# Attention score units on three PSUM banks, with V, norm transposes, Q/K, max transposes and later-key sums sharing one bank

A Trainium2 kernel in raw Bass, reviewed for correctness before it was run.

## The reference

~~~python
import numpy as np
import jax
import jax.numpy as jnp
def _softmax(x, axis=-1):
    return jax.nn.softmax(x, axis=axis)
def _gelu(x):
    return jax.nn.gelu(x, approximate=True)
def _silu(x):
    return jax.nn.silu(x)
def _sigmoid(x):
    return jax.nn.sigmoid(x)
def _layernorm(x, axis=-1, eps=1e-05):
    m = jnp.mean(x, axis=axis, keepdims=True)
    v = jnp.var(x, axis=axis, keepdims=True)
    return (x - m) / jnp.sqrt(v + eps)
def _scatter_add(tgt, idx, src, axis=0):
    return tgt.at[idx].add(src)
def _segment_sum(src, seg, n):
    return jax.ops.segment_sum(src, seg, n)
kernel_name = 'mk_seq_preln_d2_jaxref_r8_522aa0'
def setup_inputs(seed: int=0):
    np.random.seed(seed)
    _w = jnp.asarray
    def _L0_attn_setup():
        import jax, jax.numpy as jnp
        import numpy as np
        import math
        B, N, D, H = (1, 512, 128, 16)
        HS = D // H
        NEG_INF = -10000.0
        key = jax.random.key(seed)
        k1, k2, k3, k4, k5 = jax.random.split(key, 5)
        return {'encodings': jax.random.normal(k1, (B, N, D), dtype=jnp.float32), 'attn_W': jax.random.normal(k2, (D, 3 * D), dtype=jnp.float32) * 0.02, 'attn_b': jax.random.normal(k3, (3 * D,), dtype=jnp.float32) * 0.02, 'out_W': jax.random.normal(k4, (D, D), dtype=jnp.float32) * 0.02, 'out_b': jax.random.normal(k5, (D,), dtype=jnp.float32) * 0.02}
    _L0_attn_in = _L0_attn_setup()
    def _L0_ffn_setup():
        import jax, jax.numpy as jnp
        import numpy as np
        B, T, D, H, E = (4, 256, 128, 256, 8)
        TOP_K = int(E * 0.25)
        key = jax.random.key(seed)
        ks = jax.random.split(key, 6)
        x = jax.random.normal(ks[0], (B, T, D), dtype=jnp.float32)
        gate = jax.random.normal(ks[1], (D, E), dtype=jnp.float32)
        W1 = jax.random.normal(ks[2], (E, D, H), dtype=jnp.float32) * D ** (-0.5)
        b1 = jnp.zeros((E, H), dtype=jnp.float32)
        W2 = jax.random.normal(ks[3], (E, H, D), dtype=jnp.float32) * H ** (-0.5)
        b2 = jnp.zeros((E, D), dtype=jnp.float32)
        return {'x': x, 'gate': gate, 'W1': W1, 'b1': b1, 'W2': W2, 'b2': b2}
    _L0_ffn_in = _L0_ffn_setup()
    def _L1_attn_setup():
        import jax, jax.numpy as jnp
        import numpy as np
        B, S, D, H = (2, 256, 128, 16)
        HD = D // H
        key = jax.random.key(seed)
        k0, k1, k2 = jax.random.split(key, 3)
        return {'x': jax.random.normal(k0, (B, S, D), jnp.float32), 'qkv_w': jax.random.normal(k1, (D, 3 * D), jnp.float32) / np.sqrt(D).astype(np.float32), 'qkv_b': jnp.zeros((3 * D,), jnp.float32), 'out_w': jax.random.normal(k2, (D, D), jnp.float32) / np.sqrt(D).astype(np.float32), 'out_b': jnp.zeros((D,), jnp.float32)}
    _L1_attn_in = _L1_attn_setup()
    def _L1_ffn_setup():
        import jax, jax.numpy as jnp
        import numpy as np
        NUM_EXPERTS = 8
        TOP_K = 2
        key = jax.random.key(seed)
        ks = jax.random.split(key, 5)
        B, L, E, H, N = (2, 256, 128, 256, NUM_EXPERTS)
        return {'x': jax.random.normal(ks[0], (B, L, E), dtype=jnp.float32), 'gate_kernel': jax.random.normal(ks[1], (E, N), dtype=jnp.float32) / np.sqrt(E), 'w0_kernel': jax.random.normal(ks[2], (N, E, H), dtype=jnp.float32) / np.sqrt(E), 'w1_kernel': jax.random.normal(ks[3], (N, E, H), dtype=jnp.float32) / np.sqrt(E), 'wo_kernel': jax.random.normal(ks[4], (N, H, E), dtype=jnp.float32) / np.sqrt(H)}
    _L1_ffn_in = _L1_ffn_setup()
    _d = {'L0_attn_encodings': _L0_attn_in['encodings'], 'L0_attn_attn_W': _L0_attn_in['attn_W'], 'L0_attn_attn_b': _L0_attn_in['attn_b'], 'L0_attn_out_W': _L0_attn_in['out_W'], 'L0_attn_out_b': _L0_attn_in['out_b'], 'L0_ffn_gate': _L0_ffn_in['gate'], 'L0_ffn_W1': _L0_ffn_in['W1'], 'L0_ffn_b1': _L0_ffn_in['b1'], 'L0_ffn_W2': _L0_ffn_in['W2'], 'L0_ffn_b2': _L0_ffn_in['b2'], 'L1_attn_qkv_w': _L1_attn_in['qkv_w'], 'L1_attn_qkv_b': _L1_attn_in['qkv_b'], 'L1_attn_out_w': _L1_attn_in['out_w'], 'L1_attn_out_b': _L1_attn_in['out_b'], 'L1_ffn_gate_kernel': _L1_ffn_in['gate_kernel'], 'L1_ffn_w0_kernel': _L1_ffn_in['w0_kernel'], 'L1_ffn_w1_kernel': _L1_ffn_in['w1_kernel'], 'L1_ffn_wo_kernel': _L1_ffn_in['wo_kernel']}
    _x0 = _d['L0_attn_encodings']
    _d['L0_attn_encodings'] = jax.random.normal(jax.random.fold_in(jax.random.key(seed), 1), (32, 256, 128), dtype=_x0.dtype)
    del _x0
    return _d
def reference(L0_attn_encodings, L0_attn_attn_W, L0_attn_attn_b, L0_attn_out_W, L0_attn_out_b, L0_ffn_gate, L0_ffn_W1, L0_ffn_b1, L0_ffn_W2, L0_ffn_b2, L1_attn_qkv_w, L1_attn_qkv_b, L1_attn_out_w, L1_attn_out_b, L1_ffn_gate_kernel, L1_ffn_w0_kernel, L1_ffn_w1_kernel, L1_ffn_wo_kernel):
    def _L0_attn_ref(encodings, attn_W, attn_b, out_W, out_b):
        import jax, jax.numpy as jnp
        import numpy as np
        import math
        B, N, D, H = (1, 512, 128, 16)
        HS = D // H
        NEG_INF = -10000.0
        b, n, d = encodings.shape
        qkv = encodings @ attn_W + attn_b
        qkv = qkv.reshape(b, n, H, 3 * HS).transpose(0, 2, 1, 3)
        q, k, v = jnp.split(qkv, 3, axis=-1)
        scores = jnp.einsum('bhki,bhqi->bhkq', k, q) / math.sqrt(HS)
        mask = jnp.arange(n)[:, None] <= jnp.arange(n)[None, :]
        scores = jnp.where(mask, scores, jnp.float32(NEG_INF))
        prob = jax.nn.softmax(scores, axis=2)
        combined = jnp.einsum('bhkq,bhkl->bhql', prob, v)
        out = combined.transpose(0, 2, 1, 3).reshape(b, n, d)
        return out @ out_W + out_b
    def _L0_ffn_ref(x, gate, W1, b1, W2, b2):
        import jax, jax.numpy as jnp
        import numpy as np
        B, T, D, H, E = (4, 256, 128, 256, 8)
        TOP_K = int(E * 0.25)
        raw_gate = jax.nn.softmax(jnp.einsum('btd,de->bte', x, gate), axis=-1)
        topk_scores, topk_idx = jax.lax.top_k(raw_gate, TOP_K)
        mask = jax.nn.one_hot(topk_idx, E, dtype=raw_gate.dtype).sum(axis=-2)
        gate_topk = mask * raw_gate
        gate_topk = gate_topk / jnp.maximum(gate_topk.sum(axis=-1, keepdims=True), 1e-12)
        h = jax.nn.relu(jnp.einsum('btd,edh->beth', x, W1) + b1[None, :, None, :])
        expert_out = jnp.einsum('beth,ehd->betd', h, W2) + b2[None, :, None, :]
        out = jnp.einsum('bte,betd->btd', gate_topk, expert_out)
        return out
    def _L1_attn_ref(x, qkv_w, qkv_b, out_w, out_b):
        import jax, jax.numpy as jnp
        import numpy as np
        B, S, D, H = (2, 256, 128, 16)
        HD = D // H
        b, s, d = x.shape
        h, hd = (H, d // H)
        scale = 1.0 / np.sqrt(hd).astype(np.float32)
        qkv = (x @ qkv_w + qkv_b).reshape(b, s, 3, h, hd)
        q, k, v = (qkv[:, :, 0], qkv[:, :, 1], qkv[:, :, 2])
        logits = jnp.einsum('bqhd,bkhd->bhqk', q, k)
        causal_mask = jnp.triu(jnp.ones((s, s), bool), 1)
        logits = jnp.where(causal_mask, -jnp.inf, logits) * scale
        att = jax.nn.softmax(logits, axis=-1)
        out = jnp.einsum('bhqk,bkhd->bqhd', att, v).reshape(b, s, d)
        return out @ out_w + out_b
    def _L1_ffn_ref(x, gate_kernel, w0_kernel, w1_kernel, wo_kernel):
        import jax, jax.numpy as jnp
        import numpy as np
        NUM_EXPERTS = 8
        TOP_K = 2
        B, L, E = x.shape
        gate_logits = jnp.einsum('ble,en->bln', x, gate_kernel)
        top_k_weights, top_k_indices = jax.lax.top_k(gate_logits, TOP_K)
        softmax_probs = jax.nn.softmax(top_k_weights.astype(jnp.float32), axis=-1)
        weights = jnp.zeros_like(gate_logits)
        b_idx = jnp.arange(B)[:, None, None]
        l_idx = jnp.arange(L)[:, None]
        weights = weights.at[b_idx, l_idx, top_k_indices].set(softmax_probs)
        layer_w0 = jnp.einsum('ble,neh->blnh', x, w0_kernel)
        layer_w1 = jnp.einsum('ble,neh->blnh', x, w1_kernel)
        layer_mult = jax.nn.silu(layer_w0) * layer_w1
        intermediate = jnp.einsum('blnh,nhe->blne', layer_mult, wo_kernel)
        output = jnp.einsum('blne,bln->ble', intermediate, weights)
        return output
    x = L0_attn_encodings
    x = x + _L0_attn_ref(_layernorm(x, axis=-1), L0_attn_attn_W, L0_attn_attn_b, L0_attn_out_W, L0_attn_out_b)
    x = x + _L0_ffn_ref(_layernorm(x, axis=-1), L0_ffn_gate, L0_ffn_W1, L0_ffn_b1, L0_ffn_W2, L0_ffn_b2)
    x = x + _L1_attn_ref(_layernorm(x, axis=-1), L1_attn_qkv_w, L1_attn_qkv_b, L1_attn_out_w, L1_attn_out_b)
    x = x + _L1_ffn_ref(_layernorm(x, axis=-1), L1_ffn_gate_kernel, L1_ffn_w0_kernel, L1_ffn_w1_kernel, L1_ffn_wo_kernel)
    return x
_drawn_inputs = setup_inputs
def setup_inputs(seed=0):
    import zlib
    import numpy as np
    out = dict(_drawn_inputs(seed))
    spreads = {'L0_ffn_b1': (0.0, 0.1),
     'L0_ffn_b2': (0.0, 0.1),
     'L1_attn_qkv_b': (0.0, 0.1),
     'L1_attn_out_b': (0.0, 0.1)}
    factors = {'L0_attn_attn_b': 2.913}
    for name, (base, spread) in spreads.items():
        noise = np.random.default_rng([zlib.crc32(name.encode()), seed]).standard_normal(out[name].shape)
        drawn = base * np.exp(spread * noise) if base else spread * noise
        out[name] = jnp.asarray(drawn.astype(out[name].dtype))
    for name, factor in factors.items():
        out[name] = (out[name] * factor).astype(out[name].dtype)
    return out
~~~

## The kernel before

This version passed the check below.

Parts that the change does not touch are left out, as marked.

~~~python
from contextlib import ExitStack
import concourse.bass as bass
from concourse import mybir
ALU = mybir.AluOpType
ACT = mybir.ActivationFunctionType
AX = mybir.AxisListType
F32 = mybir.dt.float32
F32R = mybir.dt.float32r
BF16 = mybir.dt.bfloat16
P = 128
D = 128
SEQ = 256
TILES = SEQ // P
HEADS = 16
HD = D // HEADS
GROUPS = 4
SLOTS = HEADS // GROUPS
EXPERTS = 8
HID = 256
CHUNKS = HID // P
EPS = 1e-5
SCALE = float(HD) ** -0.5
FILL = -10000.0
FLOOR = -FILL / SCALE
NEG = -1e30
RING = 3
VG, VC = 137, 32
VW = GROUPS * VG
HIDS = 4
ATTN_SLOTS, FFN_SLOTS = 12, 8
AHEAD = 7
UNITS = 3 * GROUPS
# ... lines 33 to 70 left out
def build(nc, w, x_dram, out_dram):
    BATCHES = x_dram.shape[0]
    with ExitStack() as ctx:
        def sb(name, shape, dt=F32):
            return ctx.enter_context(nc.sbuf_tensor(name, shape, dt))
        def sem(name):
            return ctx.enter_context(nc.semaphore(name))
        X = sb("X", [P, BATCHES * TILES, D])
# ... lines 79 to 103 left out
        o_t = sb("o_t", [P, SEQ])
        ident = sb("ident", [P, P])
        mask = sb("mask", [P, P])
        later = sb("later", [P, 2, P])
        up_part = sb("up_part", [P, EXPERTS, HID], F32R)
# ... lines 109 to 130 left out
        raw_up2 = sb("raw_up2", [P, EXPERTS // 2, HID])
        q_flat = q_stack[:, :, :, :].rearrange("p a b c -> p (a b c)")
        k_flat = halves[:, :, :, :].rearrange("p a b c -> p (a b c)")
        s_flat = up_part[:, :, :].rearrange("p e h -> p (e h)")
        p_flat = probs[:, :, :, :].rearrange("p a b c -> p (a b c)")
        def up_w(k, part, e):
            if k and part:
                flat, at = (q_flat, k_flat)[e // 4], EXPERTS + e % 4
            else:
                flat, at = (k_flat if k else (q_flat, s_flat)[part]), e
            return flat[:, at * HID:(at + 1) * HID]
        def up_raw(k, e):
            return raw_up[:, e, :] if k == 0 else (raw_up2[:, e, :] if e < EXPERTS // 2 else rest2[:, e - EXPERTS // 2, :])
        rest2 = p_flat[:, 0:EXPERTS // 2 * HID].rearrange("p (e h) -> p e h", h=HID)
        hid = p_flat[:, EXPERTS * HID:(EXPERTS + HIDS * CHUNKS) * HID].rearrange("p (a c t) -> p a c t", a=HIDS, c=CHUNKS)
        silu = p_flat[:, (EXPERTS + HIDS * CHUNKS) * HID:(EXPERTS + HIDS * CHUNKS + 2 * CHUNKS) * HID].rearrange("p (a c t) -> p a c t", a=2, c=CHUNKS)
        ps = ctx.enter_context(nc.psum_tensor("ps", [P, 8, 512], F32))
        BS, BT, BO, BA, BB, BR = (0, 1), (2, 3), 4, 5, 6, 7
        U0, U1, BYS, BTR, BG = (2, 3), (4, 7), ((1, 4), (1, 5)), 6, 0
        names = """ln_mv rstd_ok xn_ok t_ps xt_hi_ok xt_lo_ok qk_ps qk_hi_ok qk_lo_ok q_zero
            v_ps v_ok s_ps s_max m_ok mt_ps m_rep st_ps p_exp p_sel pv_ok o_rows_ok ot_ps o_norm_ok
            t2_ps o_t_ok y_ps x_ok u_ps c_ok cu_ok os_ok b_ok st_ok ag_ok nm_ok mh_ok rd_ok""".split()
        S = {n: sem("a_" + n) for n in names + ["r_ok"]}
        fnames = """ln_mv rstd_ok xn_ok t_ps xt_hi_ok xt_lo_ok lg_ps t_ok e_ok g_ok gt_ps gr_ok y9_ps y9_ok
            up_ps silu_ok hid_ok y_ps x_ok st_ok ag_ok top""".split()
        F = {n: sem("f_" + n) for n in fnames}
        stacks_in = [sem(f"stacks_in{r}") for r in range(RING)]
        x_first, x_rest = sem("x_first"), sem("x_rest")
        w_attn = [sem("w_attn0"), sem("w_attn1")]
        w_raw_in = [sem("w_raw_in0"), sem("w_raw_in1")]
# ... lines 161 to 174 left out
        STACK_DMAS = 3 * SLOTS + 3
# ... lines 176 to 180 left out
        def one_tile(b, t):
            return X[:, b.number * TILES + t, :]
        def v_view(r, kt, n):
            return v_pad[:, r, kt, :].rearrange("p (g x) -> p g x", g=GROUPS)[:, :, 0:SLOTS * VC]\
                .rearrange("p g (c y) -> p g c y", c=SLOTS)[:, :, :, 0:n]
        TURNS = [(BATCHES - r + RING - 1) // RING for r in range(RING)]
        TOP = 15
        FIRST = 4
# ... lines 189 to 191 left out
        def _(sp):
# ... lines 193 to 216 left out
            for layer in range(2):
# ... lines 218 to 243 left out
                else:
                    sp.wait_ge(S["pv_ok"], BATCHES * GROUPS * 2)
                    load_up(rest2, w["up"][1][1][EXPERTS // 2:], rest2_in)
            for b in range(0, BATCHES, 4):
# ... lines 248 to 251 left out
        def _(pool):
# ... lines 253 to 278 left out
            def parts(layer):
                base = layer * BATCHES
                def rstd_of(b, M):
# ... lines 282 to 285 left out
                    else:
# ... lines 287 to 291 left out
                        ins.then_inc(S["rstd_ok"], 1)
                def select_unit(b, g, kind):
                    after(pool, S["p_exp"], b, UNITS, 3 * g + kind + 1, base)
                    pool.sem_inc(pool_passed)
                    view = probs[:, g, :, (kind - 1) * SEQ:(kind - 1) * SEQ + P]
                    nc.gpsimd.affine_select(out=view, in_=view, compare_op=ALU.is_ge, fill=0.0, base=0,
                                            pattern=[[0, SLOTS], [1, P]], channel_multiplier=-1).then_inc(S["p_sel"], 1)
                def attention(at, slot):
                    b0, b2, b3, b4 = at(0), at(2), at(3), at(4)
                    if slot == 0 and b0.exists:
                        rstd_of(b0, S)
                    if slot == 2 and b0.exists:
                        after(pool, S["xn_ok"], b0, 1, 1, base)
                        if b0.least == 0 and layer == 0:
                            pool.wait_ge(b_out_ok, 2)
                        nc.gpsimd.tensor_tensor(tiles(b0), tiles(b0), b_out[:, layer, :].unsqueeze(1).broadcast_to([P, TILES, D]),
                                                ALU.add).then_inc(S["b_ok"], 1)
                    if slot == 7 and b0.exists:
                        if layer and b0.least == 0:
                            pool.wait_ge(F["y_ps"], BATCHES * EXPERTS)
                        after(pool, S["st_ps"], at(RING), UNITS, UNITS, base)
                        pool.sem_inc(pool_passed)
                        nc.gpsimd.memset(q_stack[:, b0.ring, :, :].bitcast(F32), 0.0).then_inc(S["q_zero"], 1)
                    if slot == 2 and b4.exists and layer == 0:
                        after(pool, S["rd_ok"], b4, 1, 1, base)
                        nc.gpsimd.tensor_tensor(o_norm[:, :, :].rearrange("p t (h r) -> p (t h) r", r=HD), o_sum[:, :, :, :].rearrange("p a g r -> p (a g) r")[:, :, 0:HD],
                                                o_rden[:, :].unsqueeze(2).broadcast_to([P, TILES * HEADS, HD]), ALU.mult).then_inc(S["o_norm_ok"], 1)
                    b, u = (b2, slot - 9) if slot >= 9 else (b3, slot + 3)
                    if b.exists and u % 3:
                        select_unit(b, u // 3, u % 3)
# ... lines 322 to 327 left out
                        nc.gpsimd.tensor_tensor(gt["e"][:, :, :], base_e[:, :, :], gt["t"][:, :, :], ALU.pow).then_inc(F["e_ok"], 1)
                return attention, lambda slot: None, feed_forward
            run(pool, BATCHES, [parts(0), parts(1)])
        @block.scalar
        def _(act):
            act.wait_ge(consts_dve, 1)
            act.wait_ge(masks_ok, 2)
            for r in range(RING - 1):
                ins = nc.scalar.activation(kz[96:P, r, :, :], one_rows[96:P, :].unsqueeze(2).broadcast_to([32, HEADS, SEQ]), ACT.Copy)
            ins.then_inc(kz_ok, 1)
            def norm_t_hi(b, M, base):
                after(act, M["t_ps"], b, 1, 1, base)
                nc.scalar.activation(xt_hi[:, b.ring, :], ps[:, BB if M is S else BTR, 0:SEQ], ACT.Copy).then_inc(M["xt_hi_ok"], 1)
            def parts(layer):
                base = layer * BATCHES
                def attention(at, slot):
                    b0, b1, b2, b3, b4 = (at(i) for i in range(5))
                    b, u = (b2, slot - 9) if slot >= 9 else (b3, slot + 3)
                    if b.exists:
                        g, kind = u // 3, u % 3
                        after(act, S["st_ps"], b, UNITS, u + 1, base)
                        p = at(3) if slot >= 9 else at(4)
                        if kind == 0:
                            after(act, S["pv_ok"], p, GROUPS, g + 1, base)
                        dst = (probs[:, g, 0:2, 0:SEQ], probs[:, g, 2:4, 0:SEQ], probs[:, g, :, SEQ:3 * P])[kind]
                        nc.scalar.activation(dst, ps[:, BT[u % 2], :].rearrange("p (c q) -> p c q", q=SEQ if kind < 2 else P), ACT.Exp, scale=SCALE)\
                          .then_inc(S["p_exp"], 1)
                    if slot == 1 and b0.exists:
                        after(act, S["rstd_ok"], b0, 1, 1, base)
                        after(act, S["t_ps"], b1, 1, 1, base)
                        for t in range(TILES):
                            ins = nc.scalar.activation(xn[:, t, :], X[:, b0.number * TILES + t, :], ACT.Identity, bias=x_shift[:, t:t + 1], scale=rstd[:, t:t + 1])
                        ins.then_inc(S["xn_ok"], 1)
                    if slot == 0 and b4.exists:
                        after(act, S["pv_ok"], b4, GROUPS, GROUPS, base)
                        after(act, S["ot_ps"], at(5), 1, 1, base)
                        nc.scalar.activation(o_rows[:, :, :].rearrange("p a t -> p (a t)"), ps[:, BO, :], ACT.Copy)\
                          .then_inc(S["o_rows_ok"], 1)
                    if slot == 2 and b1.exists:
                        after(act, S["v_ps"], b1, 1, 1, base)
                        after(act, S["pv_ok"], b4, GROUPS, GROUPS, base)
                        for t in range(TILES):
                            ins = nc.scalar.activation(v_view(b1.ring, t, HD), ps[:, BB, t * P:(t + 1) * P].rearrange("p (g c r) -> p g c r", g=GROUPS, c=SLOTS), ACT.Copy)
                        ins.then_inc(S["v_ok"], 1)
                    if slot == 5 and b4.exists:
                        after(act, S["t2_ps"], b4, 1, 1, base)
                        nc.scalar.activation(o_t[:, :], ps[:, BR, 0:SEQ], ACT.Copy).then_inc(S["o_t_ok"], 1)
                    if slot == 3 and b0.exists:
                        norm_t_hi(b0, S, base)
                    if slot == 5 and b0.exists:
                        if b0.least == 0:
                            act.wait_ge(w_attn[layer], 64)
                        after(act, S["qk_ps"], b0, 1, 1, base)
                        stacks_done(act, at(RING), layer)
                        for t in range(2):
                            ins = nc.scalar.activation(halves[:, b0.ring, t, :], ps[:, BA, t * SEQ:(t + 1) * SEQ], ACT.Identity, bias=b_qk[:, layer, t:t + 1])
                        ins.then_inc(S["qk_hi_ok"], 1)
                    if slot == 7 and b2.exists:
                        after(act, S["mt_ps"], b2, 1, 1, base)
                        after(act, S["s_ps"], b2, UNITS, UNITS, base)
                        nc.scalar.activation(q_stack[96:P, b2.ring, :, :], ps[96:P, BB, 0:SEQ].unsqueeze(1).broadcast_to([32, GROUPS, SEQ]), ACT.Copy)\
                          .then_inc(S["m_rep"], 1)
                        if layer == 0:
                            after(act, S["cu_ok"], at(2 + RING), 1, 1, base)
                            nc.scalar.activation(c_fill[:, b2.ring, :, :], neg_m[:, b2.ring, :, :], ACT.Exp, bias=fill_bias[:, :], scale=SCALE)\
                              .then_inc(S["c_ok"], 1)
                def feed_forward(at, slot):
                    b0, b1, b2 = at(0), at(1), at(2)
                    if slot == 2 and b0.exists:
                        norm_t_hi(b0, F, base)
                    if slot == 3 and b1.exists and layer == 0:
                        after(act, F["gt_ps"], b1, 1, 1, base)
                        after(act, F["y9_ps"], b2, 1, 1, base)
                        nc.scalar.activation(g_rows[:, :], ps[:, BG, 0:SEQ], ACT.Copy).then_inc(F["gr_ok"], 1)
                    if b1.exists:
                        e = slot
# ... lines 404 to 420 left out
                def prepare(e):
                    if e == 0:
                        act.wait_ge(S["pv_ok"], BATCHES * GROUPS * (layer + 1))
                        for r in range(RING):
                            act.wait_ge(stacks_in[r], 16 * STACK_DMAS * TURNS[r] * (layer + 1))
# ... lines 426 to 430 left out
                    for k in range(1 + layer):
                        nc.scalar.activation(up_w(k, 0, e), up_raw(k, e), ACT.Copy).then_inc(up_hi, 1)
                return attention, prepare, feed_forward
            run(act, BATCHES, [parts(0), parts(1)])
        @block.tensor
        def _(pe):
            for layer in range(2):
                pe.wait_ge(w_attn[layer], 64)
                pe.wait_ge(b_v_wide, layer + 1)
                pe.wait_ge(consts_dve, 1)
                nc.tensor.matmul(ps[:, BR, layer * D:(layer + 1) * D], o_norm[:, layer, :], w_out[:, layer, :], start=True, stop=True, skip_group_check=True).then_inc(b_v_ps, 1)
            def parts(layer):
                base = layer * BATCHES
                def turn_norm(b, M, bank):
                    after(pe, M["xn_ok"], b, 1, 1, base)
                    if b.least == 0 and M is S and layer == 0:
                        pe.wait_ge(masks_ok, 1)
                    for t in range(TILES):
                        ins = nc.tensor.transpose(ps[:, bank, t * P:(t + 1) * P], xn[:, t, :], ident[:, :])
                    ins.then_inc(M["t_ps"], 1)
                def attention(at, slot):
                    b0, b1, b2, b3, b4 = (at(i) for i in range(5))
                    b, u = (b1, slot - 6) if slot >= 6 else (b2, slot + 6)
                    if b.exists:
                        g, kind = u // 3, u % 3
                        qt, kt = (0, 1, 1)[kind], (0, 0, 1)[kind]
                        if u == 0:
                            if b.least == 0 and layer == 0:
                                pe.wait_ge(kz_ok, 2)
                            stacks_done(pe, b, layer)
                        if u >= 2:
                            after(pe, S["s_max"], b, UNITS, u - 1, base)
                        else:
                            after(pe, S["s_max"], at(2), UNITS, UNITS - 1 + u, base)
                        bank = ps[:, BS[u % 2], :]
                        nc.tensor.matmul(bank, q_stack[:, b.ring, g, qt * P:(qt + 1) * P], kz[:, b.ring, g * SLOTS:(g + 1) * SLOTS, kt * P:(kt + 1) * P],
                                         start=True, stop=True, skip_group_check=True).then_inc(S["s_ps"], 1)
                    if slot == 7 and b2.exists:
                        after(pe, S["m_ok"], b2, 1, 1, base)
                        after(pe, S["xt_lo_ok"], b0, 1, 1, base)
                        for t in range(TILES):
                            ins = nc.tensor.transpose(ps[:, BB, t * P:(t + 1) * P], m_pad[:, t, :].bitcast(F32), ident[:, :])
                        ins.then_inc(S["mt_ps"], 1)
                    b, u = (b2, slot - 9) if slot >= 9 else (b3, slot + 3)
                    if b.exists:
                        g, kind = u // 3, u % 3
                        if u == 0:
                            after(pe, S["m_rep"], b, 1, 1, base)
                        if u >= 2:
                            after(pe, S["p_exp"], b, UNITS, u - 1, base)
                        else:
                            after(pe, S["p_exp"], at(3), UNITS, UNITS - 1 + u, base)
                        heads, kt = (range(2), range(2, 4), range(4))[kind], kind // 2
                        for j, c in enumerate(heads):
                            n = SEQ - kt * P
                            ins = nc.tensor.matmul(ps[:, BT[u % 2], j * n:(j + 1) * n], kz[:, b.ring, g * SLOTS + c, kt * P:(kt + 1) * P],
                                                   q_stack[:, b.ring, g, kt * P:], start=True, stop=True, skip_group_check=True)
                        ins.then_inc(S["st_ps"], 1)
                    if slot in (2, 5, 8, 11) and b3.exists:
                        g = (slot - 2) // 3
                        after(pe, S["p_sel"], b3, 2 * GROUPS, 2 * g + 2, base)
                        if g == 0:
                            after(pe, S["v_ok"], b3, 1, 1, base)
                            after(pe, S["o_rows_ok"], b4, 1, 1, base)
                        col = 0 if g < 3 else SEQ
                        for kt in range(TILES):
                            for c in range(SLOTS):
                                lo = g * P + c * VC if g < 3 else 3 * VG + c * VC
                                ins = nc.tensor.matmul(ps[32 * c:32 * c + 32, BO, col + kt * P:col + SEQ], v_pad[:, b3.ring, kt, lo:lo + 32],
                                                       probs[:, g, c, 0:SEQ] if kt == 0 else probs[:, g, c, SEQ:3 * P],
                                                       start=(kt == 0 and g in (0, 3)), stop=(kt == 1), skip_group_check=True)
                        ins.then_inc(S["pv_ok"], 1)
                    if slot == 2 and b4.exists:
                        after(pe, S["o_rows_ok"], b4, 1, 1, base)
                        after(pe, S["x_ok"], at(5), 1, 1, base)
                        for half in range(2):
                            for t in range(TILES):
                                ins = nc.tensor.transpose(ps[:, BR, (2 * half + t) * P:(2 * half + t + 1) * P], o_rows[:, half, t * P:(t + 1) * P], ident[:, :])
                        ins.then_inc(S["ot_ps"], 1)
                    if slot == 4 and b4.exists:
                        after(pe, S["o_norm_ok"], b4, 1, 1, base)
                        for t in range(TILES):
                            ins = nc.tensor.transpose(ps[:, BR, t * P:(t + 1) * P], o_norm[:, t, :], ident[:, :])
                        ins.then_inc(S["t2_ps"], 1)
                    if slot == 6 and b4.exists:
                        after(pe, S["o_t_ok"], b4, 1, 1, base)
                        for t in range(TILES):
                            ins = nc.tensor.matmul(ps[:, BR, SEQ + t * P:SEQ + (t + 1) * P], o_t[:, t * P:(t + 1) * P], w_out[:, layer, :], start=True, stop=True, skip_group_check=True)
                        ins.then_inc(S["y_ps"], 1)
                    if slot == 1 and b1.exists:
                        after(pe, S["m_rep"], b3, 1, 1, base)
                        after(pe, S["xt_lo_ok"], b1, 1, 1, base)
                        for t in range(TILES):
                            for j, (a, ww) in enumerate(((xt_hi, w_hi), (xt_lo, w_hi), (xt_hi, w_lo))):
                                ins = nc.tensor.matmul(ps[:, BB, t * P:(t + 1) * P], a[:, b1.ring, t * P:(t + 1) * P], ww[:, layer, 2, :], start=(j == 0), stop=(j == 2), skip_group_check=True)
                        ins.then_inc(S["v_ps"], 1)
                    if slot == 3 and b0.exists:
                        after(pe, S["v_ok"], b1, 1, 1, base)
                        turn_norm(b0, S, BB)
                    if slot == 5 and b0.exists:
                        after(pe, S["xt_lo_ok"], b0, 1, 1, base)
                        if b0.least == 0:
                            pe.wait_ge(w_split, 2)
                        after(pe, S["qk_lo_ok"], b1, 1, 1, base)
                        if layer == 0:
                            after(pe, S["cu_ok"], b3, 1, 1, base)
                        for t in range(2):
                            for j, (a, ww) in enumerate(((xt_hi, w_hi), (xt_lo, w_hi), (xt_hi, w_lo))):
                                ins = nc.tensor.matmul(ps[:, BA, t * SEQ:(t + 1) * SEQ], ww[:, layer, t, :], a[:, b0.ring, :], start=(j == 0), stop=(j == 2), skip_group_check=True)
                        ins.then_inc(S["qk_ps"], 1)
                    if slot == 0 and b3.exists and layer == 0:
                        if b3.least == 0:
                            pe.wait_ge(masks_ok, 5)
                        after(pe, S["v_ok"], b3, 1, 1, base)
                        after(pe, S["qk_lo_ok"], b1, 1, 1, base)
                        for t, kt, m, first in ((0, 0, 0, True), (0, 1, 1, False), (1, 1, 0, True)):
                            vv = v_view(b3.ring, kt, HD + 1)
                            ins = nc.tensor.matmul(ps[:, BA, t * 144:(t + 1) * 144], later[:, m, :], vv, start=first, stop=(kt == 1), skip_group_check=True)
                        ins.then_inc(S["u_ps"], 1)
                ups = 1 if layer == 0 else 2
                def feed_forward(at, slot):
                    b0, b1, b2 = at(0), at(1), at(2)
                    if slot == 2 and b1.exists and layer == 0:
                        after(pe, F["g_ok"], b1, 1, 1, base)
                        for t in range(TILES):
                            ins = nc.tensor.transpose(ps[:, BG, t * P:(t + 1) * P], g_pad[:, b1.ring, t, :], ident[:, :])
                        ins.then_inc(F["gt_ps"], 1)
                    if slot == 4 and b1.exists and layer == 0:
                        after(pe, F["gr_ok"], b1, 1, 1, base)
                        after(pe, F["y9_ok"], b2, 1, 1, base)
                        for t in range(TILES):
                            ins = nc.tensor.matmul(ps[:, BG, SEQ + t * P:SEQ + (t + 1) * P], g_rows[:, t * P:(t + 1) * P], b_down[:, :], start=True, stop=True, skip_group_check=True)
                        ins.then_inc(F["y9_ps"], 1)
                    if b1.exists:
                        e = slot
                        if e == 0:
                            after(pe, F["xt_lo_ok"], b1, 1, 1, base)
                        if b1.least == 0:
                            if e == 0:
# ... lines 570 to 577 left out
                        for k in range(ups):
                            bank = (U0, U1)[k][e % 2]
                            for ch in range(CHUNKS):
                                for j, (a, part) in enumerate(((xt_hi, 0), (xt_lo, 0), (xt_hi, 1))):
                                    ins = nc.tensor.matmul(ps[:, bank, ch * SEQ:(ch + 1) * SEQ], up_w(k, part, e)[:, ch * P:(ch + 1) * P], a[:, b1.ring, :], start=(j == 0), stop=(j == 2), skip_group_check=True)
                        ins.then_inc(F["up_ps"], 1)
                    b, e = (b1, slot - 2) if slot >= 2 else (b2, slot + EXPERTS - 2)
# ... lines 585 to 613 left out
        def _(dve):
# ... lines 615 to 624 left out
            for r in range(RING):
                for g in range(GROUPS):
                    at = g * VG + HD
                    ins = nc.vector.memset(v_pad[:, r, :, at:at + 3 * VC + 1:VC], 1.0)
            ins.then_inc(consts_dve, 1)
# ... lines 630 to 634 left out
            for layer in range(2):
                dve.wait_ge(w_attn[layer], 64)
                nc.vector.tensor_copy(o_norm[:, layer, :], b_v[:, layer:layer + 1].broadcast_to([P, D])).then_inc(b_v_wide, 1)
                dve.wait_ge(w_raw_in[layer], 16)
                link(nc.vector.tensor_copy(w_hi[:, layer, :, :], w_raw[:, layer, :, :]))
                nc.vector.tensor_tensor(w_lo[:, layer, :, :], w_raw[:, layer, :, :], w_hi[:, layer, :, :].bitcast(F32), ALU.subtract).then_inc(w_split, 1)
            dve.wait_ge(b_v_ps, 2)
            for layer in range(2):
                nc.vector.tensor_tensor(b_out[:, layer, :], b_out[:, layer, :], ps[:, BR, layer * D:(layer + 1) * D], ALU.add).then_inc(b_out_ok, 1)
            dve.wait_ge(masks_ok, 2)
            nc.vector.tensor_copy(kz[96:P, RING - 1, :, :], one_rows[96:P, :].unsqueeze(2).broadcast_to([32, HEADS, SEQ])).then_inc(kz_ok, 1)
            def parts(layer):
                base = layer * BATCHES
                def stats_of(b, M, fill=lambda pieces: None):
                    if M is F:
                        after(dve, S["x_ok"], b, 1, 1, base)
                    elif layer:
# ... lines 652 to 659 left out
                        ins = nc.vector.bn_aggr(mv[:, t, :], stats[:, t, :])
                    ins.then_inc(M["ag_ok"], 1)
                    fill(2)
                    after(dve, M["ag_ok"], b, 1, 1, base)
                    nc.vector.tensor_scalar(var_eps[:, :], mv[:, :, 1], EPS, None, ALU.add).then_inc(M["ln_mv"], 1)
                def norm_of(b):
                    after(dve, F["rstd_ok"], b, 1, 1, base)
                    for t in range(TILES):
                        ins = nc.vector.tensor_scalar(xn[:, t, :], one_tile(b, t), mv[:, t, 0:1], rstd[:, t:t + 1], ALU.subtract, ALU.mult)
                    ins.then_inc(F["xn_ok"], 1)
                def norm_t_lo(b, M):
                    after(dve, M["xt_hi_ok"], b, 1, 1, base)
                    nc.vector.tensor_tensor(xt_lo[:, b.ring, :], ps[:, BB if M is S else BTR, 0:SEQ], xt_hi[:, b.ring, :].bitcast(F32), ALU.subtract).then_inc(M["xt_lo_ok"], 1)
                def attention(at, slot):
                    b0, b1, b2, b3, b4 = (at(i) for i in range(5))
                    b, u = (b1, slot - 6) if slot >= 6 else (b2, slot + 6)
                    g, kind = u // 3, u % 3
                    sent = [0]
                    def maximum(pieces):
                        for c in range(sent[0], pieces if b.exists else 0):
                            if c == 0:
                                if u == 0 and b.least == 0 and layer == 0:
                                    dve.wait_ge(masks_ok, 5)
                                after(dve, S["s_ps"], b, UNITS, u + 1, base)
                            if kind != 1:
                                if c == 0:
                                    dve.sem_inc(dve_passed)
                                ins = nc.vector.tensor_tensor_reduce(out=ps[:, BS[u % 2], c * P:(c + 1) * P], in0=ps[:, BS[u % 2], c * P:(c + 1) * P], in1=mask[:, :], scale=-1.0, scalar=3e38,
                                                                     op0=ALU.add, op1=ALU.min, accum_out=neg_max[:, b.ring, kind, g * SLOTS + c:g * SLOTS + c + 1])
                            elif c == 0:
                                ins = nc.vector.tensor_reduce(neg_max[:, b.ring, kind, g * SLOTS:(g + 1) * SLOTS], ps[:, BS[u % 2], :].rearrange("p (c k) -> p c k", c=SLOTS),
                                                              AX.X, ALU.max, negate=True)
                            if c == (0 if kind == 1 else SLOTS - 1):
                                ins.then_inc(S["s_max"], 1)
                        sent[0] = max(sent[0], pieces)
                    if slot == 0 and b0.exists:
                        if layer == 0 and b0.least == 0:
                            dve.wait_ge(x_first, 16)
                        if layer == 0 and b0.least == FIRST:
                            dve.wait_ge(x_rest, 16)
                        stats_of(b0, S, maximum)
                    if slot == 1 and b3.exists and layer == 0:
                        after(dve, S["u_ps"], b3, 1, 1, base)
                        after(dve, S["c_ok"], b3, 1, 1, base)
                        for t in range(TILES):
                            out = c_u[:, b3.ring, t * SLOTS:(t + 1) * SLOTS, :, :]
                            ins = nc.vector.tensor_tensor(out, ps[:, BA, t * 144:(t + 1) * 144].rearrange("p (g c r) -> p c g r", g=GROUPS, c=SLOTS),
                                                          c_fill[:, b3.ring, t, :].rearrange("p (g c) -> p c g", g=GROUPS).unsqueeze(3).broadcast_to([P, SLOTS, GROUPS, HD + 1]), ALU.mult)
                        ins.then_inc(S["cu_ok"], 1)
                    if slot == 6 and b2.exists:
                        nm, m = neg_max[:, b2.ring, :, :], neg_m[:, b2.ring, :, :]
                        after(dve, S["s_max"], b2, UNITS, UNITS, base)
                        if layer == 0:
                            after(dve, S["c_ok"], at(2 + RING), 1, 1, base)
# ... lines 714 to 720 left out
                        after(dve, S["mt_ps"], at(3), 1, 1, base)
                        nc.vector.tensor_copy(m_pad[:, :, 96:P:2], m).then_inc(S["mh_ok"], 1)
                        maximum(2)
                        after(dve, S["mh_ok"], b2, 1, 1, base)
                        nc.vector.tensor_tensor(m_pad[:, :, 97:P:2], m, m_pad[:, :, 96:P:2].bitcast(F32), ALU.subtract).then_inc(S["m_ok"], 1)
                    if slot == 7 and b0.exists:
                        after(dve, S["qk_hi_ok"], b0, 1, 1, base)
                        for t in range(2):
                            ins = nc.vector.scalar_tensor_tensor(out=halves[:, b0.ring, 2 + t, :], in0=ps[:, BA, t * SEQ:(t + 1) * SEQ], scalar=b_qk[:, layer, t:t + 1],
                                                                 in1=halves[:, b0.ring, t, :].bitcast(F32), op0=ALU.add, op1=ALU.subtract)
                        ins.then_inc(S["qk_lo_ok"], 1)
                    maximum(SLOTS)
                    if slot == 2 and b4.exists:
                        after(dve, S["ot_ps"], b4, 1, 1, base)
# ... lines 735 to 737 left out
                        if layer == 0:
# ... lines 739 to 741 left out
                            after(dve, S["os_ok"], b4, 1, 1, base)
                            nc.vector.reciprocal(rden, o_sum[:, :, :, HD]).then_inc(S["rd_ok"], 1)
                        else:
                            for gg, src in sums:
# ... lines 746 to 754 left out
                    if slot == 8 and b4.exists:
                        after(dve, S["y_ps"], b4, 1, 1, base)
                        after(dve, S["b_ok"], b4, 1, 1, base)
                        nc.vector.tensor_tensor(tiles(b4), tiles(b4), ps[:, BR, SEQ:2 * SEQ].rearrange("p (t d) -> p t d", t=TILES), ALU.add).then_inc(S["x_ok"], 1)
                def prepare(e):
                    for k in range(1 + layer):
                        dve.wait_ge(up_hi, EXPERTS * layer + e * (1 + layer) + k + 1)
                        nc.vector.tensor_tensor(up_w(k, 1, e), up_raw(k, e), up_w(k, 0, e).bitcast(F32), ALU.subtract).then_inc(up_split, 1)
                def feed_forward(at, slot):
                    b0, b1, b2 = at(0), at(1), at(2)
# ... lines 765 to 785 left out
                    if slot == 0 and b0.exists:
                        if b0.least == 0 and layer == 0:
                            dve.wait_ge(w_gate_in, 64)
                            link(nc.vector.tensor_copy(gate_hi[:, :, :], gate_raw[:, :, :]))
                            nc.vector.tensor_tensor(gate_lo[:, :, :], gate_raw[:, :, :], gate_hi[:, :, :].bitcast(F32), ALU.subtract).then_inc(w_split, 1)
                        stats_of(b0, F)
                    if slot == 1 and b0.exists:
# ... lines 793 to 798 left out
                def top_two(b, part):
# ... lines 800 to 810 left out
                    if part == 0:
                        logits = ps[:, BG, 0:TILES * EXPERTS].rearrange("p (t e) -> p t e", t=TILES)
                        after(dve, F["lg_ps"], b, 1, 1, base)
                        chained(nc.vector.tensor_reduce(gs["v1"][:, :], logits, AX.X, ALU.max))
                        nc.vector.tensor_tensor(gt["t"][:, :, :], logits, wide(gs["v1"]), ALU.subtract).then_inc(F["t_ok"], 1)
                        after(dve, F["t_ok"], b, 1, 1, base)
                        chained(nc.vector.tensor_scalar(gt["hot"][:, :, :], gt["t"][:, :, :], 0.0, None, ALU.is_ge))
# ... lines 818 to 833 left out
def kernel(**inputs):
# ... lines 835 to 839 left out
    def dram(name, a):
        a = _np.ascontiguousarray(a)
        arrays[name] = a
        return nc.dram_tensor(name, a.shape, mybir.dt.from_np(a.dtype), kind="ExternalInput").ap()
# ... lines 844 to 863 left out
    out = nc.dram_tensor("out", x.shape, F32, kind="ExternalOutput").ap()
# ... lines 865 to 868 left out
~~~

## The change

The score matmuls get a third PSUM bank, so TensorE can run three units ahead of VectorE's row-max reduction instead of two. Bank 6 is freed for this by moving the V projection, the normalised-input transposes and the max transposes into bank 5, which already held the Q/K projection and the later-key sums. New semaphore waits on TensorE serialise the five users of bank 5 within each trip. The feed-forward bank assignment stays as it was.

~~~diff
--- before.py
+++ after.py
@@ -144,9 +144,9 @@
         rest2 = p_flat[:, 0:EXPERTS // 2 * HID].rearrange("p (e h) -> p e h", h=HID)
         hid = p_flat[:, EXPERTS * HID:(EXPERTS + HIDS * CHUNKS) * HID].rearrange("p (a c t) -> p a c t", a=HIDS, c=CHUNKS)
         silu = p_flat[:, (EXPERTS + HIDS * CHUNKS) * HID:(EXPERTS + HIDS * CHUNKS + 2 * CHUNKS) * HID].rearrange("p (a c t) -> p a c t", a=2, c=CHUNKS)
         ps = ctx.enter_context(nc.psum_tensor("ps", [P, 8, 512], F32))
-        BS, BT, BO, BA, BB, BR = (0, 1), (2, 3), 4, 5, 6, 7
+        BS, BT, BO, BA, BR = (0, 1, 6), (2, 3), 4, 5, 7
         U0, U1, BYS, BTR, BG = (2, 3), (4, 7), ((1, 4), (1, 5)), 6, 0
         names = """ln_mv rstd_ok xn_ok t_ps xt_hi_ok xt_lo_ok qk_ps qk_hi_ok qk_lo_ok q_zero
             v_ps v_ok s_ps s_max m_ok mt_ps m_rep st_ps p_exp p_sel pv_ok o_rows_ok ot_ps o_norm_ok
             t2_ps o_t_ok y_ps x_ok u_ps c_ok cu_ok os_ok b_ok st_ok ag_ok nm_ok mh_ok rd_ok""".split()
@@ -336,9 +336,9 @@
                 ins = nc.scalar.activation(kz[96:P, r, :, :], one_rows[96:P, :].unsqueeze(2).broadcast_to([32, HEADS, SEQ]), ACT.Copy)
             ins.then_inc(kz_ok, 1)
             def norm_t_hi(b, M, base):
                 after(act, M["t_ps"], b, 1, 1, base)
-                nc.scalar.activation(xt_hi[:, b.ring, :], ps[:, BB if M is S else BTR, 0:SEQ], ACT.Copy).then_inc(M["xt_hi_ok"], 1)
+                nc.scalar.activation(xt_hi[:, b.ring, :], ps[:, BA if M is S else BTR, 0:SEQ], ACT.Copy).then_inc(M["xt_hi_ok"], 1)
             def parts(layer):
                 base = layer * BATCHES
                 def attention(at, slot):
                     b0, b1, b2, b3, b4 = (at(i) for i in range(5))
@@ -366,9 +366,9 @@
                     if slot == 2 and b1.exists:
                         after(act, S["v_ps"], b1, 1, 1, base)
                         after(act, S["pv_ok"], b4, GROUPS, GROUPS, base)
                         for t in range(TILES):
-                            ins = nc.scalar.activation(v_view(b1.ring, t, HD), ps[:, BB, t * P:(t + 1) * P].rearrange("p (g c r) -> p g c r", g=GROUPS, c=SLOTS), ACT.Copy)
+                            ins = nc.scalar.activation(v_view(b1.ring, t, HD), ps[:, BA, t * P:(t + 1) * P].rearrange("p (g c r) -> p g c r", g=GROUPS, c=SLOTS), ACT.Copy)
                         ins.then_inc(S["v_ok"], 1)
                     if slot == 5 and b4.exists:
                         after(act, S["t2_ps"], b4, 1, 1, base)
                         nc.scalar.activation(o_t[:, :], ps[:, BR, 0:SEQ], ACT.Copy).then_inc(S["o_t_ok"], 1)
@@ -384,9 +384,9 @@
                         ins.then_inc(S["qk_hi_ok"], 1)
                     if slot == 7 and b2.exists:
                         after(act, S["mt_ps"], b2, 1, 1, base)
                         after(act, S["s_ps"], b2, UNITS, UNITS, base)
-                        nc.scalar.activation(q_stack[96:P, b2.ring, :, :], ps[96:P, BB, 0:SEQ].unsqueeze(1).broadcast_to([32, GROUPS, SEQ]), ACT.Copy)\
+                        nc.scalar.activation(q_stack[96:P, b2.ring, :, :], ps[96:P, BA, 0:SEQ].unsqueeze(1).broadcast_to([32, GROUPS, SEQ]), ACT.Copy)\
                           .then_inc(S["m_rep"], 1)
                         if layer == 0:
                             after(act, S["cu_ok"], at(2 + RING), 1, 1, base)
                             nc.scalar.activation(c_fill[:, b2.ring, :, :], neg_m[:, b2.ring, :, :], ACT.Exp, bias=fill_bias[:, :], scale=SCALE)\
@@ -457,20 +457,21 @@
                         if u == 0:
                             if b.least == 0 and layer == 0:
                                 pe.wait_ge(kz_ok, 2)
                             stacks_done(pe, b, layer)
-                        if u >= 2:
-                            after(pe, S["s_max"], b, UNITS, u - 1, base)
+                        if u >= 3:
+                            after(pe, S["s_max"], b, UNITS, u - 2, base)
                         else:
-                            after(pe, S["s_max"], at(2), UNITS, UNITS - 1 + u, base)
-                        bank = ps[:, BS[u % 2], :]
+                            after(pe, S["s_max"], at(2), UNITS, UNITS - 2 + u, base)
+                        bank = ps[:, BS[u % 3], :]
                         nc.tensor.matmul(bank, q_stack[:, b.ring, g, qt * P:(qt + 1) * P], kz[:, b.ring, g * SLOTS:(g + 1) * SLOTS, kt * P:(kt + 1) * P],
                                          start=True, stop=True, skip_group_check=True).then_inc(S["s_ps"], 1)
                     if slot == 7 and b2.exists:
                         after(pe, S["m_ok"], b2, 1, 1, base)
+                        after(pe, S["qk_lo_ok"], b0, 1, 1, base)
                         after(pe, S["xt_lo_ok"], b0, 1, 1, base)
                         for t in range(TILES):
-                            ins = nc.tensor.transpose(ps[:, BB, t * P:(t + 1) * P], m_pad[:, t, :].bitcast(F32), ident[:, :])
+                            ins = nc.tensor.transpose(ps[:, BA, t * P:(t + 1) * P], m_pad[:, t, :].bitcast(F32), ident[:, :])
                         ins.then_inc(S["mt_ps"], 1)
                     b, u = (b2, slot - 9) if slot >= 9 else (b3, slot + 3)
                     if b.exists:
                         g, kind = u // 3, u % 3
@@ -518,16 +519,19 @@
                             ins = nc.tensor.matmul(ps[:, BR, SEQ + t * P:SEQ + (t + 1) * P], o_t[:, t * P:(t + 1) * P], w_out[:, layer, :], start=True, stop=True, skip_group_check=True)
                         ins.then_inc(S["y_ps"], 1)
                     if slot == 1 and b1.exists:
                         after(pe, S["m_rep"], b3, 1, 1, base)
+                        after(pe, S["qk_lo_ok"], b1, 1, 1, base)
+                        if layer == 0:
+                            after(pe, S["cu_ok"], b3, 1, 1, base)
                         after(pe, S["xt_lo_ok"], b1, 1, 1, base)
                         for t in range(TILES):
                             for j, (a, ww) in enumerate(((xt_hi, w_hi), (xt_lo, w_hi), (xt_hi, w_lo))):
-                                ins = nc.tensor.matmul(ps[:, BB, t * P:(t + 1) * P], a[:, b1.ring, t * P:(t + 1) * P], ww[:, layer, 2, :], start=(j == 0), stop=(j == 2), skip_group_check=True)
+                                ins = nc.tensor.matmul(ps[:, BA, t * P:(t + 1) * P], a[:, b1.ring, t * P:(t + 1) * P], ww[:, layer, 2, :], start=(j == 0), stop=(j == 2), skip_group_check=True)
                         ins.then_inc(S["v_ps"], 1)
                     if slot == 3 and b0.exists:
                         after(pe, S["v_ok"], b1, 1, 1, base)
-                        turn_norm(b0, S, BB)
+                        turn_norm(b0, S, BA)
                     if slot == 5 and b0.exists:
                         after(pe, S["xt_lo_ok"], b0, 1, 1, base)
                         if b0.least == 0:
                             pe.wait_ge(w_split, 2)
@@ -542,8 +546,9 @@
                         if b3.least == 0:
                             pe.wait_ge(masks_ok, 5)
                         after(pe, S["v_ok"], b3, 1, 1, base)
                         after(pe, S["qk_lo_ok"], b1, 1, 1, base)
+                        after(pe, S["m_rep"], b3, 1, 1, base)
                         for t, kt, m, first in ((0, 0, 0, True), (0, 1, 1, False), (1, 1, 0, True)):
                             vv = v_view(b3.ring, kt, HD + 1)
                             ins = nc.tensor.matmul(ps[:, BA, t * 144:(t + 1) * 144], later[:, m, :], vv, start=first, stop=(kt == 1), skip_group_check=True)
                         ins.then_inc(S["u_ps"], 1)
@@ -668,9 +673,9 @@
                         ins = nc.vector.tensor_scalar(xn[:, t, :], one_tile(b, t), mv[:, t, 0:1], rstd[:, t:t + 1], ALU.subtract, ALU.mult)
                     ins.then_inc(F["xn_ok"], 1)
                 def norm_t_lo(b, M):
                     after(dve, M["xt_hi_ok"], b, 1, 1, base)
-                    nc.vector.tensor_tensor(xt_lo[:, b.ring, :], ps[:, BB if M is S else BTR, 0:SEQ], xt_hi[:, b.ring, :].bitcast(F32), ALU.subtract).then_inc(M["xt_lo_ok"], 1)
+                    nc.vector.tensor_tensor(xt_lo[:, b.ring, :], ps[:, BA if M is S else BTR, 0:SEQ], xt_hi[:, b.ring, :].bitcast(F32), ALU.subtract).then_inc(M["xt_lo_ok"], 1)
                 def attention(at, slot):
                     b0, b1, b2, b3, b4 = (at(i) for i in range(5))
                     b, u = (b1, slot - 6) if slot >= 6 else (b2, slot + 6)
                     g, kind = u // 3, u % 3
@@ -683,12 +688,12 @@
                                 after(dve, S["s_ps"], b, UNITS, u + 1, base)
                             if kind != 1:
                                 if c == 0:
                                     dve.sem_inc(dve_passed)
-                                ins = nc.vector.tensor_tensor_reduce(out=ps[:, BS[u % 2], c * P:(c + 1) * P], in0=ps[:, BS[u % 2], c * P:(c + 1) * P], in1=mask[:, :], scale=-1.0, scalar=3e38,
+                                ins = nc.vector.tensor_tensor_reduce(out=ps[:, BS[u % 3], c * P:(c + 1) * P], in0=ps[:, BS[u % 3], c * P:(c + 1) * P], in1=mask[:, :], scale=-1.0, scalar=3e38,
                                                                      op0=ALU.add, op1=ALU.min, accum_out=neg_max[:, b.ring, kind, g * SLOTS + c:g * SLOTS + c + 1])
                             elif c == 0:
-                                ins = nc.vector.tensor_reduce(neg_max[:, b.ring, kind, g * SLOTS:(g + 1) * SLOTS], ps[:, BS[u % 2], :].rearrange("p (c k) -> p c k", c=SLOTS),
+                                ins = nc.vector.tensor_reduce(neg_max[:, b.ring, kind, g * SLOTS:(g + 1) * SLOTS], ps[:, BS[u % 3], :].rearrange("p (c k) -> p c k", c=SLOTS),
                                                               AX.X, ALU.max, negate=True)
                             if c == (0 if kind == 1 else SLOTS - 1):
                                 ins.then_inc(S["s_max"], 1)
                         sent[0] = max(sent[0], pieces)
~~~

## The check

The check is the build for the chip, then a run in the instruction-level simulator with its race detector on. The run must end, and the outputs must be finite and agree with the reference within bounds. The ways it can end:

A. it passes
B. a data race: two accesses to the same memory (SBUF, PSUM or DRAM) that nothing orders, a PSUM bank conflict among them
C. a semaphore race: a wait that different increments can meet, or an increment or clear that is not ordered with a wait and can change what the wait sees
D. deadlock or hang: instructions wait on each other for ever, whether the build finds the cycle, the simulator stops, or the run times out
E. NaN or inf turns up in an output or on the way
F. wrong values: finite, but they differ from the reference by more than the check allows
G. a read of memory that was never written or still holds another tile's data, or an access out of bounds
H. the build refuses the kernel: no space, an operand or instruction that the hardware rules do not allow, or a check of the builder such as low-precision accumulation
I. the chip stops the program with an error

## The review, before the run

**Bank 5 (`BA`), steady state.** This deserves the least trust, since five producers now share one bank. The Trainium skill's PSUM page makes the unit of conflict bank × quadrant, so disjoint columns do not help. For trip i, with b0=i, the chain is:
- Slot 0, u(i-3), layer 0 only. The last writer was the max transpose at slot 7 of trip i-1, for batch i-3. The new `after(pe, S["m_rep"], b3, ...)` covers its ScalarE read, and `qk_lo_ok` b1 covers the Q/K reads.
- Slot 1, V(i-1). `cu_ok` b3 covers VectorE's read of u, and `m_rep` b3 and `qk_lo_ok` b1 cover layer 1, where u is absent.
- Slot 3, `turn_norm`. `v_ok` b1 covers ScalarE's V copy.
- Slot 5, Q/K. `xt_lo_ok` b0 suffices because VectorE waits `xt_hi_ok` before it reads.
- Slot 7, max transpose. The new `qk_lo_ok` b0 suffices because VectorE waits `qk_hi_ok` first.

**Fill.** Trip 0 has no V. Trip 1's V waits `qk_lo_ok` of batch 0. The first max transpose is at trip 2, and trip 3 waits on its `m_rep`. All are closed.

**Drain, where b0 is missing.**
- Trip 32: V(31) is read by ScalarE at slot 2, and the b0 waits of the max transpose of batch 30 do not cover that read. At slot 6 TensorE waits for 8 `p_exp` counts of b3. ScalarE issues the eighth at slot 4, after the V copy. The old kernel had the same dependence on bank 6.
- Trip 33: u(30) is read by VectorE at slot 1. `m_ok` for batch 31 comes at slot 6 on the same in-order engine, and TensorE waits for it.
- Trip 34: u(31) waits `m_rep` of 31.

**Score banks.** A batch has 12 units and 12 % 3 = 0, so the bank is always `(0,1,6)[kind]` across batches. Unit u reuses the bank of u-3, so it needs u-2 counts, which is `UNITS, u - 2`. For u=0,1,2 it needs 10, 11 and 12 counts of the previous batch, which is `UNITS - 2 + u` on `at(2)`. Units 0 to 5 run at slots 6 to 11 with b=b1, so `at(2)` is the right predecessor. VectorE uses the same `u % 3`.

**Looser `s_max` lag.** The other TensorE writes to banks that VectorE reads have their own waits: `x_ok` and `o_norm_ok` on `BR`, and the chain above on `BA`. Nothing visible leaned on the tighter lag.

**Phase changes.**
- Bank 6 is also `BTR`. Its last attention unit finishes before `m_ok` of batch 31, which TensorE has waited for before feed-forward.
- Going back, TensorE waits feed-forward `xt_lo_ok` long before unit 2 of layer 1.
- Bank 5 is free in layer-0 feed-forward, where `BYS` is (1,4). In layer 1 `BYS` is (1,5), but TensorE waited `m_rep` before the last batch's transposed scores.

**Deadlock.**
- TensorE at slot 7 waits for VectorE's slot-7 `qk_lo_ok`. That instruction precedes `maximum(SLOTS)` of slot 7, so it needs only score unit 0 from TensorE slot 6 and `qk_hi_ok` from ScalarE slot 5. Neither needs TensorE slot 7.
- TensorE at slot 1 waits `cu_ok`. VectorE needs u and score unit 6, both issued at TensorE slot 0, and `c_ok` from the previous trip.
- TensorE at slot 0 waits `m_rep`, which needs only the previous trip.
- No cycle is visible.

**Accumulation bits.** Every multi-step group in bank 5 completes before the next `start=True`. Transposes are mixed with closed groups, as they were in old bank 6.

**Names and coverage.** Every visible use of `BB` is rewritten, with three writers matched by four readers, so a stale reference in the omitted lines is unlikely. Each score matmul fills all 512 columns of its bank, and `m_rep` reads only the 256 transposed columns.

**Semaphores.** No increment was added. The new waits reuse single-producer counters.

**Numerics.** The arithmetic is unchanged.

Residual risk lies in the omitted VectorE slots and in how the detector treats the drain.

A 90%, B 4%, C 1%, D 2%, E 0.5%, F 1%, G 0.5%, H 1%, I 0%.

Forecast: A

## The result

The version passed the check.

## An earlier try

An earlier version of this change failed with a data race:

~~~text
PsumBankConflict: PSUM bank conflict (core 0): Activation READ(ps) and the earlier PE WRITE(ps) both use PSUM bank 5, partitions 0-31, and nothing orders them: the earlier instruction is PE instruction #16 and engine Activation is only synchronized with PE instructions through #10. Two engines may not access one 2048-byte PSUM bank within the same 32-partition quadrant at the same time, reads included and whether or not their bytes overlap (here partitions 0-127 on PE and 0-127 on Activation): the bank is one single-ported RAM per partition and the hardware does not arbitrate. On trn2 the NEFF runs to completion and NRT reports TRAINIUM_NC_ERROR_TYPE_PSUM_COLLISION (NRT_EXEC_COMPLETED_WITH_ERR, code 1004), a colliding read can return corrupted data and a colliding Activation or DVE write is mostly dropped; measured for every pairing of a PE write, an Activation read or write and a DVE read or write in one block, clean across quadrants and across banks. Order the two with a semaphore wait, or put them on different banks. (neuron-cc's scheduler fences such pairs, in a pass concourse does not run; Tile serializes the accesses to each PSUM bank.)
[cut]
~~~

From that version to this one:

~~~diff
--- before.py
+++ after.py
@@ -514,18 +514,19 @@
                             ins = nc.tensor.transpose(ps[:, BR, t * P:(t + 1) * P], o_norm[:, t, :], ident[:, :])
                         ins.then_inc(S["t2_ps"], 1)
                     if slot == 6 and b4.exists:
                         after(pe, S["o_t_ok"], b4, 1, 1, base)
                         for t in range(TILES):
                             ins = nc.tensor.matmul(ps[:, BR, SEQ + t * P:SEQ + (t + 1) * P], o_t[:, t * P:(t + 1) * P], w_out[:, layer, :], start=True, stop=True, skip_group_check=True)
                         ins.then_inc(S["y_ps"], 1)
                     if slot == 1 and b1.exists:
                         after(pe, S["m_rep"], b3, 1, 1, base)
+                        after(pe, S["qk_lo_ok"], b1, 1, 1, base)
                         if layer == 0:
                             after(pe, S["cu_ok"], b3, 1, 1, base)
                         after(pe, S["xt_lo_ok"], b1, 1, 1, base)
                         for t in range(TILES):
                             for j, (a, ww) in enumerate(((xt_hi, w_hi), (xt_lo, w_hi), (xt_hi, w_lo))):
                                 ins = nc.tensor.matmul(ps[:, BA, t * P:(t + 1) * P], a[:, b1.ring, t * P:(t + 1) * P], ww[:, layer, 2, :], start=(j == 0), stop=(j == 2), skip_group_check=True)
                         ins.then_inc(S["v_ps"], 1)
                     if slot == 3 and b0.exists:
                         after(pe, S["v_ok"], b1, 1, 1, base)
~~~

## Which parts matter

Each of these was run through the same check:

- the change without its part at lines 148 to 340 (from `BS, BT, BO, BA, BB, BR = (0, 1), (2, 3), 4, 5, 6, 7`) of the kernel before: was refused by the build ("IndexError: tuple index out of range /   line 617, in _: run(pe, BATCHES, [parts(0), parts(1)]) /   line 69, in run: pipeline(eng, count, 4, ATTN_SLOTS, attention, AHEAD if layer else 0, with_attention)")

## Why

The change puts five users on bank 5 and frees bank 6 for scores, so each hand-over on bank 5 needs TensorE to wait for the last reader. The skill's PSUM page counts a collision per bank and quadrant, reads included, so separate columns do not help.

**Q/K to V.** This is the hand-over the earlier try lacked. At slot 1 that version waited on `m_rep` b3, `cu_ok` b3 and `xt_lo_ok` b1.

Trip 1 is the exposed case. There b3 does not exist, so the first two order nothing, and `xt_lo_ok` of batch 0 was given before Q/K was issued.

Counting TensorE instructions from 1, without the waits, fits the report:
- 2 bias matmuls are #1–2.
- 2 transposes of trip 0 are #3–4.
- 6 Q/K matmuls of trip 0 are #5–10.
- 6 V matmuls of trip 1 are #11–16.

ScalarE's `halves` copy had waited `qk_ps`, hence "through #10". V's write is #16. The line `after(pe, S["qk_lo_ok"], b1, 1, 1, base)` at slot 1 closes it. It covers ScalarE as well, because VectorE waits `qk_hi_ok` before its own read. That line is the whole difference between the failing and the passing version.

The gap sits in the pipeline's fill. From trip 3 on, slot 7 of the trip before has already waited `qk_lo_ok` of the same batch. In layer 0, slot 0 waits for it again.

**Q/K to the max transposes.** Slot 7 has `after(pe, S["qk_lo_ok"], b0, 1, 1, base)`. The `m_ok` wait cannot replace it, because VectorE gives `m_ok` at slot 6 and reads Q/K at slot 7. Leaving the line out was not run.

**Max transposes to the next trip.** Slots 0 and 1 wait `m_rep` b3. TensorE has already waited for that batch's `m_rep` at slot 9, under `if u == 0`, so by reading these two waits are repeats. Removing them was not run.

**u to V, V to the transposes, transposes to Q/K.**
- `cu_ok` b3 at slot 1 orders V behind VectorE's read of u in layer 0.
- `v_ok` b1 at slot 3 orders the norm transposes behind ScalarE's V copy.
- `xt_lo_ok` b0 at slot 5 orders Q/K behind both readers of the transposes.

**Drain.** With 32 batches, trip 32 has no new b0, so the slot-7 waits on b0 do not cover ScalarE's copy of V(31). V(31) and the max transposes of batch 30 then have no direct wait between them. TensorE's slot-6 wait for eight `p_exp` counts orders them: ScalarE issues the eighth at slot 4, after the V copy at slot 2.

**Score banks.** Unit u reuses the bank of unit u-3, so it needs u-2 counts, as in `after(pe, S["s_max"], b, UNITS, u - 2, base)`. Units 0, 1 and 2 need 10, 11 and 12 counts of the batch before, which `UNITS - 2 + u` gives. Had the branch stayed `u >= 2`, unit 2 would have asked `after` for 0 counts of its own batch. The body of `after` is in lines left out, so whether that still waits for unit 11 of the batch before cannot be read here, and it was not run. VectorE uses the same `u % 3`.

The run without lines 148 to 340 stops with an IndexError. By reading, `BS` then has two entries under `u % 3`; the run shows that these parts go together and says nothing about ordering.

**Not settled.** Which of the other new waits are needed was not run. The feed-forward hand-over of banks 5 and 6 lies partly in lines left out; for those the pass is the evidence.

## On a chip

The drain order rests on ScalarE finishing its V copy before a later exponential raises `p_exp`; the skill's PSUM page calls the ScalarE queue strict FIFO, but no chip run is shown. Nor is anything shown about whether the third score bank saves time once five users take turns on bank 5.

## The review in hindsight

The forecast was right. The step that decided it is "Trip 1's V waits `qk_lo_ok` of batch 0." That is the hand-over on which the earlier try failed. The review reached it by tracing the fill separately from the steady state, where other waits would have covered it.

The drain step, "ScalarE issues the eighth at slot 4, after the V copy", also holds on the printed lines: it finds an indirect order where the waits on b0 give none.

One point is left unsaid: the review rightly says of slot 0 that "The new `after(pe, S["m_rep"], b3, ...)` covers its ScalarE read". TensorE had already waited on that `m_rep` at slot 9, under `if u == 0`. The review thus does not separate waits that carry the order from repeats. The verdict is unaffected.

## What to carry to other kernels

When several producers are moved onto one PSUM bank, list them in issue order and find, for each neighbouring pair, the wait or waits that cover every reader, on each engine that reads; separate columns of the bank do not count. Do this again for the first and last trips of a pipeline, because a wait on a batch that does not exist yet orders nothing: the earlier try here failed where trip 1 had no such batch. When a ring of banks grows from two to three, work out the wait counts again and check again which first units look back to the batch before.
